# A change to a kernel

A Trainium2 kernel in Tile. Each change is traced through the code before it is run; then its result is given, and at the end why.

## The inputs

The reference program's inputs, by name, type and shape:

~~~text
x: float32 [4, 256, 256]
ctx_512: float32 [4, 64, 64]
g_xattn: float32 [4]
g_ffn: float32 [4]
L0_xattn_Wq: float32 [2048, 256]
L0_xattn_w_kc_q: float32 [16, 128, 192]
L0_xattn_w_kc_kv: float32 [16, 128, 64]
L0_xattn_W_qr: float32 [16, 192, 64]
L0_xattn_W_kr: float32 [16, 64, 64]
L0_xattn_Wo: float32 [256, 2048]
L0_ffn_gate_w: float32 [16, 256]
L0_ffn_gate_b: float32 [16]
L0_ffn_w1: float32 [16, 176, 256]
L0_ffn_b1: float32 [16, 176]
L0_ffn_w2: float32 [16, 256, 176]
L0_ffn_b2: float32 [16, 256]
L0_ffn_w3: float32 [16, 176, 256]
L0_ffn_b3: float32 [16, 176]
L0_ffn_ws1: float32 [352, 256]
L0_ffn_bs1: float32 [352]
L0_ffn_ws2: float32 [256, 352]
L0_ffn_bs2: float32 [256]
L0_ffn_ws3: float32 [352, 256]
L0_ffn_bs3: float32 [352]
L1_xattn_Wq: float32 [2048, 256]
L1_xattn_w_kc_q: float32 [16, 128, 192]
L1_xattn_w_kc_kv: float32 [16, 128, 64]
L1_xattn_W_qr: float32 [16, 192, 64]
L1_xattn_W_kr: float32 [16, 64, 64]
L1_xattn_Wo: float32 [256, 2048]
L1_ffn_w1: float32 [1024, 256]
L1_ffn_b1: float32 [1024]
L1_ffn_w2: float32 [256, 1024]
L1_ffn_b2: float32 [256]
L2_xattn_Wq: float32 [256, 256]
L2_xattn_Wkv_expand: float32 [512, 64]
L2_xattn_Wout: float32 [256, 256]
L2_ffn_weight: float32 [256, 256]
L2_ffn_bias: float32 [256]
L3_xattn_Wq: float32 [256, 256]
L3_xattn_Wkv_expand: float32 [512, 64]
L3_xattn_Wout: float32 [256, 256]
L3_ffn_gate_w: float32 [256, 8]
L3_ffn_w_gate_up: float32 [8, 256, 1024]
L3_ffn_w_down: float32 [8, 512, 256]
L3_ffn_shared_gate_up: float32 [256, 1024]
L3_ffn_shared_down: float32 [512, 256]
~~~

## The kernel

This version passes the check below. Parts that the changes do not touch are left out, as marked.

~~~python
from contextlib import ExitStack
import numpy as np
import concourse.bass as bass
import concourse.tile as tile
from concourse import mybir
from concourse.masks import make_identity
from concourse._compat import with_exitstack
F32 = mybir.dt.float32
BF16 = mybir.dt.bfloat16
F16 = mybir.dt.float16
I32 = mybir.dt.int32
U32 = mybir.dt.uint32
AF = mybir.ActivationFunctionType
ALU = mybir.AluOpType
AX = mybir.AxisListType
P = 128
B, S, D = 4, 256, 256
T = B * S
NT = T // P
TH = 512
NG = T // TH
TPG = TH // P
L, DC = 64, 64
NH, DK, CQ, CQH, R = 16, 128, 192, 96, 64
NP = NH // 2
NQ = NH // 4
# ... lines 27 to 30 left out
ROUND = 12582912.0
# ... lines 32 to 48 left out
C_SLOTS = 3
# ... lines 50 to 52 left out
def tile_flamingo(ctx: ExitStack, tc: tile.TileContext, a: dict, out: bass.AP):
    nc = tc.nc
    const = ctx.enter_context(tc.tile_pool(name="const", bufs=1))
    sb = ctx.enter_context(tc.tile_pool(name="sb", bufs=2))
    dram = ctx.enter_context(tc.tile_pool(name="dram", bufs=1, space=bass.MemoryType.DRAM))
    psum = ctx.enter_context(tc.tile_pool(name="psum", bufs=2, space=bass.MemoryType.PSUM))
    def ps_mm():
        return psum.tile([P, 512], F32, tag="mm", name="mm", bufs=4)
    def ps_wide():
        return psum.tile([P, 2, 512], F32, tag="wide", name="wide", bufs=2)
    def t4(shape, name, dtype=F32):
        return sb.tile(shape, dtype, tag="t4", name=name, bufs=6)
    def region(tag, cols, name):
        return sb.tile([P, cols], F32, tag=tag, name=name, bufs=1)
# ... lines 67 to 82 left out
    def small(shape, name, bufs=3):
        return sb.tile(shape, F32, tag=name, name=name, bufs=bufs)
    kept: dict = {}
    copies = [0]
    def evacuate(dst, src):
        copies[0] += 1
        if copies[0] % 2:
            nc.scalar.copy(dst, src)
        else:
            nc.vector.tensor_copy(dst, src)
    stream = const.tile([P, NT, D], F32, tag="x", name="x")
# ... lines 94 to 96 left out
        engine.dma_start(out=x[t], in_=a["x"][t * P : (t + 1) * P, :])
    for t in range(TPG):
        load_x(t, nc.scalar if t % 2 else nc.sync)
    ident = const.tile([P, P], F32, tag="ident", name="ident")
    make_identity(nc, ident)
    ones = const.tile([P, P], F32, tag="ones", name="ones")
# ... lines 103 to 105 left out
    def output_bias(name, src):
        c = const.tile([P, D], F32, tag="b2", name=name)
        nc.gpsimd.dma_start(out=c[: src.shape[0]], in_=src)
        return c
# ... lines 110 to 121 left out
    which = take(4)
    block = take(NB0)
# ... lines 124 to 131 left out
    before = take(P, left16)
# ... lines 133 to 140 left out
    tg = const.tile([P, 8], F32, tag="tg", name="tg")
# ... lines 142 to 172 left out
    at = [0, 0]
# ... lines 174 to 176 left out
            w = sb.tile([P, 2048], F32, tag="C", name=f"w_{name}", bufs=C_SLOTS)
# ... lines 178 to 180 left out
    def used(name):
        del loaded[name]
        at[1] += 1
        issue()
    def load_experts0(lo, hi):
        w = big[:, lo * W0 : hi * W0].rearrange("p (e n) -> p e n", n=W0)
        for name, parts, at, n in (("w13", P, 0, W0U), ("w2", FC0, W0U, 2 * D)):
# ... lines 188 to 191 left out
    def load_experts3(lo, hi, after=None):
# ... lines 193 to 223 left out
    context = sb.tile([P, 512], F32, tag="low", name="context", bufs=1)
    ctx2, kvr = (context[:, i * B * DC : (i + 1) * B * DC].rearrange("p (b d) -> p b d", b=B) for i in range(2))
    nc.sync.dma_start(out=ctx2.rearrange("p b d -> p (b d)"), in_=a["ctx"])
    b2_0 = const.tile([P, D], F32, tag="b2", name="b2_0")[:X0]
    nc.sync.dma_start(out=b2_0, in_=a["L0_b2"])
    def prepare():
        work = t4([P, 1024], "work")
        bd_v = work[:, : B * P].rearrange("p (b l) -> p b l", b=B)
        rot = work[:, B * P : B * (P + DC)].rearrange("p (b d) -> p b d", b=B)
        nc.gpsimd.memset(bd_v, 0.0)
        hd = DC // 2
        cos_k = ropek[:, 0:1, :].to_broadcast([P, B, DC])
        nc.vector.tensor_tensor(kvr, ctx2, cos_k, ALU.mult)
        for lo, hi in ((0, hd), (hd, 0)):
            sin_k = ropek[:, 1:2, lo : lo + hd].to_broadcast([P, B, hd])
            nc.vector.tensor_tensor(rot[:, :, lo : lo + hd], ctx2[:, :, hi : hi + hd], sin_k, ALU.mult)
        nc.vector.tensor_tensor(kvr, kvr, rot, ALU.add)
        yield
# ... lines 242 to 244 left out
        yield
        ps = ps_mm()
        for b in range(B):
            nc.tensor.transpose(ps[:, b * P : (b + 1) * P], bd_v[:, b, :], ident)
        nc.scalar.copy(bd_k.rearrange("p b l -> p (b l)"), ps)
        yield
        ps = ps_mm()
        for b in range(B):
            nc.tensor.transpose(ps[:DC, b * P : (b + 1) * P], ctx2[:, b, :], ident)
        nc.scalar.copy(ctxT.rearrange("d b j l -> d (b j l)"), ps[:DC, :])
        yield
        bias_t = sb.tile([P, 512], F32, tag="low", name="bias_t", bufs=1)[:96, : 2 * F0]
        nc.sync.dma_start(out=bias_t, in_=a["L0_b13"])
        nc.vector.tensor_copy(causal16, causal)
        nc.vector.tensor_copy(ident16, ident)
        nc.vector.tensor_copy(shared_is, shared_32)
        nc.vector.memset(ones16, 1.0)
        yield
        yield
        yield
        nc.vector.tensor_copy(bias_0, bias_t)
        for rows in (slice(32, 64), slice(64, 96), slice(64, 96)):
            nc.vector.tensor_tensor(bias_t[rows], bias_t[rows], bias_0[rows], ALU.subtract)
            nc.vector.tensor_copy(bias_0[rows], bias_t[rows])
            yield
        zeros = t4([P, 1024], "zeros")
        nc.gpsimd.memset(zeros, 0.0)
        for half in range(2):
            zeroed(sums0[1][half * TH : (half + 1) * TH], zeros)
        for sums in (*sums0, *sums3):
            zeroed(sums[T:], zeros)
        yield
    sums0 = [dram.tile([T + P, D], F32, tag=f"sums0{i}", name=f"sums0{i}") for i in range(2)]
    sums3 = [dram.tile([T + P, D], F32, tag="sums3", name="sums3")]
    def zeroed(rows, zeros):
        nc.sync.dma_start(out=rows.rearrange("(p r) d -> p (r d)", p=P), in_=zeros[:, : rows.shape[0] * D // P])
    def tiled(rows, layer):
        order = "(p t) d -> p t d" if layer == 0 else "(t p) d -> p t d"
        return rows[:T].rearrange(order, t=NT)
# ... lines 284 to 290 stand in the diff
            nc.vector.bn_stats(st, x[g * TPG + i])
            nc.vector.bn_aggr(mv[:, i, :], st)
        rstd = small([P, TPG], "rstd")
# ... lines 294 to 301 stand in the diff
            xn.append(n)
        return xn
    def transposed(tiles, dtype=F32):
        xT = sb.tile([P, 2, TH], dtype, tag="xT", name="xT", bufs=2)
        for c in range(2):
            ps = ps_mm()
            for i, n in enumerate(tiles):
                nc.tensor.transpose(ps[:, i * P : (i + 1) * P], n[:, c * P : (c + 1) * P], ident)
            evacuate(xT[:, c, :], ps)
        return xT
    def normalised():
        out = []
        for g in range(NG):
            xn = layernorm(g)
            out.append((transposed(xn), xn))
        return out
    def mm2(ps, w, xT):
        for c in range(2):
            nc.tensor.matmul(ps, w(c), xT[:, c, :], start=(c == 0), stop=(c == 1))
    def exponentials(e, src):
        groups, n = e.shape[1], e.shape[2]
        mx = sb.tile([P, 16], F32, tag="mx", name="mx", bufs=3)[:, :groups]
        nc.vector.tensor_reduce(mx, src, AX.X, ALU.max)
        nc.vector.tensor_tensor(e, src, mx.unsqueeze(2).to_broadcast([P, groups, n]), ALU.subtract)
        nc.scalar.activation(e, e, AF.Exp)
    def weights(e):
        groups, n = e.shape[1], e.shape[2]
        sm = sb.tile([P, 16], F32, tag="sm", name="sm", bufs=3)[:, :groups]
        nc.vector.tensor_reduce(sm, e, AX.X, ALU.add)
        nc.vector.reciprocal(sm, sm)
        nc.gpsimd.tensor_tensor(e, e, sm.unsqueeze(2).to_broadcast([P, groups, n]), ALU.mult)
# ... lines 333 to 335 left out
    def transposed_pairs(e):
        aT = t4([P, NP, P], "attnT")
        ev = e.rearrange("p h l -> p (h l)")
        for half in range(2):
            ps = ps_mm()
            for i in range(4):
                pr = half * 4 + i
                nc.tensor.transpose(ps[:, i * P : (i + 1) * P], ev[:, pr * P : (pr + 1) * P], ident)
            nc.scalar.copy(aT[:, half * 4 : half * 4 + 4, :].rearrange("p i t -> p (i t)"), ps)
# ... lines 345 to 353 stand in the diff
                gated_add(i - 3, outs.pop(i - 3)[:, :D], gate)
            if 1 <= i <= NT:
                weights(made[i - 1])
            if 2 <= i < NT + 2:
                outs[i - 2] = attend(i - 2, made.pop(i - 2))
    def in_turn(n, first, second):
        pending = None
        for i in range(n):
            made = first(i)
            if pending is not None:
# ... lines 364 to 366 left out
    def fold_scores0():
        wqk = region("wqk", 2048, "wqk0")
        wide = wqk[:, :1024].rearrange("p (f i s d) -> p f i s d", f=NQ, i=2, s=2)
        rest = wqk[:, 1024:1536].rearrange("p (f s d) -> p f s d", f=NQ, s=2)
        rT = w_rk0[:, : NP * CQ].rearrange("r (h q) -> r h q", h=NP)
        kT = w_rk0[:, NP * CQ :].rearrange("r (h d) -> r h d", h=NP)
        for f2 in range(NQ // 2):
            wides = [ps_mm() for _ in range(2)]
            rests = [ps_mm() for _ in range(2)]
            for f in range(2):
                for i in range(2):
                    for s in range(2):
                        h = (f2 * 2 + f) * 2 + i
                        for up in range(2):
                            rows = slice(up * R, (up + 1) * R)
                            at_ = ((f * 2 + i) * 2 + s) * DC
                            nc.tensor.matmul(
                                wides[up][rows, at_ : at_ + DC],
                                rT[rows, h, s * 64 : (s + 1) * 64],
                                kT[rows, h, :],
# ... lines 387 to 389 left out
            for f in range(2):
                for i in range(2):
                    for s in range(2):
                        h = (f2 * 2 + f) * 2 + i
                        for up in range(2):
                            rows = slice(up * R, (up + 1) * R)
                            lo, at_ = up * R + i * 32, (f * 2 + s) * DC
                            nc.tensor.matmul(
                                rests[up][lo : lo + 32, at_ : at_ + DC],
                                rT[rows, h, 128 + s * 32 : 128 + (s + 1) * 32],
                                kT[rows, h, :],
                                start=True,
                                stop=True,
                                tile_position=(up * R, lo),
                            )
            fs = slice(f2 * 2, f2 * 2 + 2)
            for up in range(2):
                rows = slice(up * R, (up + 1) * R)
                evacuate(wide[rows, fs].rearrange("p f i s d -> p (f i s d)"), wides[up][rows])
# ... lines 409 to 441 left out
    def fold_output(w_kv, parts):
        wvo = sb.tile([P, NP, D], F32, tag="wvo", name="wvo", bufs=1)
        kv = w_kv.rearrange("k (h d) -> k h d", h=NH)
        h0 = 0
        for part in parts:
            w_o, n, done = part()
# ... lines 448 to 478 left out
    def latent_attend(qcT, wvo, gate, swapped=False):
        vos: dict = {}
        def values(b):
# ... lines 482 to 497 left out
        def scores(t):
# ... lines 499 to 514 left out
        def attend(t, e):
# ... lines 516 to 521 left out
    def attention0(gate):
        xT = [transposed(layernorm(0))]
        fold_queries0(0)
        qcT = latents()
        ring = region("weff", 2048, "rotated").rearrange("p (i s t) -> p i s t", i=2, s=2)
# ... lines 527 to 551 left out
        def to_latent(f, g):
# ... lines 553 to 556 left out
            for s in range(2):
                for i in range(2):
                    half = i ^ g
# ... lines 560 to 570 left out
        def rest_to_latent(f):
            sums[f, 1] = [ps_mm() for _ in range(2)]
            qrs = [made.pop(6 * f + 2 + g) for g in range(NG)]
            for s in range(2):
                for g in range(NG):
                    for i in range(2):
                        for up in range(2):
                            lo, half = up * 64 + i * 32, i ^ g
# ... lines 579 to 621 left out
        wvo = at_once(output)
        for e in (0, 4, 8):
            load_experts0(e, e + 4)
        latent_attend(qcT, wvo, gate, swapped=True)
        load_experts0(12, 16)
    def fold1():
        w_qr = loaded["L1_qr"][:CQH].rearrange("q (s h r) -> q s h r", s=2, h=NH)
        inner = t4([P, NP, DK], "inner")
        for h8 in range(2):
            w_kcT = loaded[f"L1_qk{h8}"][:CQH].rearrange("q (h s k) -> q h s k", h=NP, s=2)
            ps = ps_mm()
            for i in range(4):
                for s in range(2):
                    for j in range(2):
                        nc.tensor.matmul(
                            ps[j * R : (j + 1) * R, i * DK : (i + 1) * DK],
                            w_qr[:, s, h8 * NP + 2 * i + j, :],
# ... lines 639 to 642 left out
            evacuate(inner[:, h8 * 4 : h8 * 4 + 4, :].rearrange("r i k -> r (i k)"), ps)
            used(f"L1_qk{h8}")
            yield
        used("L1_qr")
        w_kr = loaded["L1_kv"][:, NH * DC : NH * DC + NP * DC].rearrange("r (i d) -> r i d", i=NP)
        folded = t4([DK, NP, 2, DC], "folded")
        pss = [ps_mm() for _ in range(2)]
        for i in range(NP):
# ... lines 651 to 655 left out
        for j, ps in enumerate(pss):
            evacuate(folded[:, :, j, :], ps.rearrange("k (i d) -> k i d", i=NP))
        folded = folded.rearrange("k i j d -> k (i j) d")
        yield
        weff = region("weff", 2048, "weff").rearrange("p (c n) -> p c n", c=2)
        for h8 in range(2):
            w_q = loaded[f"L1_wq{h8}"].rearrange("k (h d) -> k h d", h=NP)
            for c in range(2):
                ps = ps_mm()
                for i in range(NP):
                    nc.tensor.matmul(
                        ps[:, i * DC : (i + 1) * DC],
                        w_q[:, i, c * P : (c + 1) * P],
                        folded[:, h8 * NP + i, :],
# ... lines 670 to 672 left out
                evacuate(weff[:, c, h8 * 512 : (h8 + 1) * 512], ps)
                if c:
                    used(f"L1_wq{h8}")
                yield
        wvo = yield from fold_output(loaded["L1_kv"][:, : NH * DC], streamed("L1_wo", 2048, NP))
        used("L1_kv")
        return weff, wvo
    def attention1(gate):
        weff, wvo = kept.pop("fold1")
        ternary = ternary1()
        qcT = latents()
        xT = [transposed(layernorm(0))]
        for g in range(NG):
            for pr in range(NP):
                if g == 0 and pr == NP // 2:
                    xT.append(transposed(layernorm(1)))
                ps = ps_mm()
                mm2(ps, lambda c: weff[:, c, pr * P : (pr + 1) * P], xT[g])
                evacuate(qcT[g][:, pr, :], ps)
                if len(xT) == NG:
                    next(ternary, None)
        for _ in ternary:
# ... lines 695 to 708 stand in the diff
                    kT[:, b : b + 1, :].to_broadcast([P, 4, L]),
                    which.unsqueeze(2).to_broadcast([P, 4, L]),
                    ALU.mult,
                )
        for b in range(B):
            ps = ps_mm()
            nc.tensor.matmul(
                ps[:, :D], ctxT[:, b].rearrange("d j l -> d (j l)"), w_kv[:, D : 2 * D], start=True, stop=True
            )
# ... lines 718 to 732 stand in the diff
            products.append(pss)
        for pss in products:
            q = sb.tile([P, 2, TH], F32, tag="xT", name="qT", bufs=2)
            for half, ps in enumerate(pss):
                nc.scalar.mul(q[:, half, :], ps, 0.25)
            qT.append(q)
        def scores(t):
            g, i = divmod(t, TPG)
            ps = ps_wide()
            masked = t % 2 == 0
            if masked:
                for a in range(2):
                    nc.tensor.matmul(
                        ps[:, a, :].rearrange("p (h l) -> p h l", l=L),
                        ident16,
                        causal16.unsqueeze(1).to_broadcast([P, 8, L]),
# ... lines 749 to 751 left out
            for half in range(2):
                for a in range(2):
                    rows = slice(a * L, (a + 1) * L)
                    nc.tensor.matmul(
                        ps[:, a, half * D : (half + 1) * D],
                        qT[g][rows, half, i * P : (i + 1) * P],
                        kbd[rows, half, t // 2].rearrange("p i l -> p (i l)"),
                        start=not masked,
                        stop=(half == 1 or not masked),
                    )
            e = t4([P, NH, L], "attn")
            src = ps.rearrange("p a (h l) -> p (a h) l", l=L)
            mx = small([P, NH], "mx")
            nc.vector.tensor_reduce(mx, src, AX.X, ALU.max)
            for a in range(2):
                nc.vector.tensor_tensor(
# ... lines 768 to 771 left out
                    .unsqueeze(3)
                    .to_broadcast([P, 2, 4, L]),
                    ALU.subtract,
# ... lines 775 to 777 left out
        def attend(t, e):
            aT = transposed_pairs(e)
            ps = ps_mm()
            for pr in range(NP):
                half, r = divmod(pr, 4)
                nc.tensor.matmul(
                    ps[r * 32 : (r + 1) * 32, half * P : (half + 1) * P],
                    vbd[:, t // 2, pr].rearrange("p j d -> p (j d)"),
                    aT[:, pr, :],
                    start=True,
                    stop=True,
                    tile_position=(0, r * 32),
                )
            cT = sb.tile([P, 2 * P], F32, tag="xn", name="ctxTok", bufs=6)
            nc.scalar.copy(cT, ps[:, : 2 * P])
            ps = ps_mm()
            for half in range(2):
                nc.tensor.matmul(
# ... lines 796 to 812 stand in the diff
            g, i = divmod(t, TPG)
            for c in range(2):
                nc.tensor.matmul(
                    lg[:, t * n : (t + 1) * n], xT[g][:, c, i * P : (i + 1) * P], w[:, c, :], start=(c == 0), stop=(c == 1)
                )
        probs = cut([P, NT, n])
        softmax_inplace(probs, lg[:, : NT * n].rearrange("p (t e) -> p t e", e=n))
        yield
        m = n + 8 - keep
        ranked = cut([P, NT, m])
        nc.vector.memset(ranked[:, :, n:], LOWEST)
        if bias is None:
            nc.vector.tensor_copy(ranked[:, :, :n], probs)
        else:
            nc.vector.tensor_tensor(
                ranked[:, :, :n], probs, bias.unsqueeze(1).to_broadcast([P, NT, n]), ALU.add
# ... lines 829 to 838 left out
        yield
        mask = cut([P, NT, n])
        nc.vector.tensor_tensor(mask, taken[:, :, :n], ranked[:, :, :n], ALU.not_equal)
        cw = sb.tile([P, NT, X0], F32, tag="cw", name="cw", bufs=1)[:, :, : n + extra]
        if extra:
            nc.gpsimd.memset(cw[:, :, n:], 1.0)
        nc.vector.tensor_tensor(cw[:, :, :n], mask, probs, ALU.mult)
        if bias is None:
            total = small([P, NT], "total", 1)
            nc.vector.tensor_reduce(total, top[:, :, :keep], AX.X, ALU.add)
            nc.vector.reciprocal(total, total)
            nc.vector.tensor_tensor(
                cw[:, :, :n], cw[:, :, :n], total.unsqueeze(2).to_broadcast([P, NT, n]), ALU.mult
            )
        gated = cut([P, NT, n])
        nc.vector.tensor_scalar(gated, cw[:, :, :n], gate, None, ALU.mult)
        yield
        return cw, gated, mask
    def placed(mask, n, keep, nb, stride, number, cut, keeping):
        order = [cut([P, NT, 8 + n]) for _ in range(2)]
# ... lines 859 to 864 left out
        ps = ps_mm()
        pos_ps = ps[:, : (NT + 1) * n].rearrange("p (t e) -> p t e", e=n)
        nc.tensor.matmul(pos_ps, before, m16, start=True, stop=False)
        for j in range(1, NT + 1):
            nc.tensor.matmul(pos_ps[:, j:, :], ones16, m16[:, : NT + 1 - j, :], start=False, stop=(j == NT))
        step, at = 1, 0
        while step < n:
            a_, b_ = order[at], order[1 - at]
            nc.vector.tensor_tensor(b_[:, :, 8:], a_[:, :, 8:], a_[:, :, 8 - step : 8 - step + n], ALU.add)
            step, at = 2 * step, 1 - at
# ... lines 875 to 883 left out
        first = cut([P, n])
# ... lines 885 to 913 left out
        hit = [cut([P, NT, P], F16) for _ in range(2)]
        val = [cut([P, NT, nb], F16) for _ in range(2)]
        ps = ps_mm()
        src = ps[:, :nb]
        for k in range(keep):
            h, v = hit[k % 2], val[k % 2]
            for t in range(NT):
                m = k * NT + t
                nc.vector.tensor_scalar(h[:, t, :], place, off[:, m : m + 1], None, ALU.is_equal)
                nc.vector.tensor_scalar(
                    v[:, t, :], block16[:, :nb], blk[:, m : m + 1], number[:, t : t + 1], ALU.is_equal, ALU.mult
# ... lines 925 to 933 left out
            yield
        none = cut([P, nb])
        scatter = keeping([P, nb], I32)
        gather = keeping([P, nb], I32)
        nc.vector.tensor_scalar(none, src, 0.0, spare, ALU.is_equal, ALU.mult)
        nc.vector.scalar_tensor_tensor(scatter, src, -1.0, none, ALU.add, ALU.add)
        nc.vector.tensor_scalar(gather, scatter, T - 1, None, ALU.bitwise_and)
        passed = own.rearrange("p k m -> p (k m)").bitcast(F16)[:, : nb * n].rearrange("p (b e) -> p b e", e=n)
        expert = keeping([P, nb])
        offset = keeping([1, nb], I32)
        used_blocks = keeping([1, 1], I32)
        nc.vector.tensor_copy(used_blocks, ends[0:1, n - 1 : n])
        nc.vector.tensor_tensor(
            passed,
            block[:, :nb].unsqueeze(2).to_broadcast([P, nb, n]),
            ends.unsqueeze(1).to_broadcast([P, nb, n]),
            ALU.is_ge,
        )
        nc.vector.tensor_reduce(expert, passed, AX.X, ALU.add)
        nc.vector.tensor_scalar(expert, expert, n - 1.0, None, ALU.min)
        nc.vector.tensor_scalar(offset, expert[0:1], float(stride), None, ALU.mult)
        return gather, scatter, expert, offset, used_blocks
    def stored(normal, layer, n):
        xd = dram.tile([T, D + n], F32, tag=f"xd{layer}", name=f"xd{layer}")
        for g, xn in enumerate(normal):
            for i, n in enumerate(xn):
                t = g * TPG + i
                nc.sync.dma_start(out=tiled(xd, layer)[:, t, :D], in_=n)
        return xd
    def with_weights(xd, layer, gated):
        nc.sync.dma_start(out=tiled(xd, layer)[:, :, D:], in_=gated)
    class Experts:
        def __init__(self, route, xd, n, nb, stride, width, chunk, sums, w, bias, hTs, between, rows, hot, room):
            self.gather, self.scatter, self.expert, self.offset, self.used = route
            self.xd, self.experts, self.nb, self.stride = xd, n, nb, stride
            self.width, self.chunk, self.n = width, chunk, width // chunk
            self.sums, self.w, self.bias, self.hTs = sums, w, bias, hTs
            self.between = between
            self.rows, self.hot, self.room = rows, hot, room
            self.held: list = []
            self.hits: dict = {}
            self.ring = [sb.tile([P, 4, D], F32, tag="xT", name="ring", bufs=2) for _ in range(2)]
            self.weight: dict = {}
            self.xs: dict = {}
            self.at: dict = {}
            self.st: dict = {}
        def fetch(self, b):
            xs = sb.tile([P, D + self.experts], F32, tag="xn", name="xs", bufs=6)
            nc.gpsimd.indirect_dma_start(
                out=xs,
                out_offset=None,
                in_=self.xd,
                in_offset=bass.IndirectOffsetOnAxis(ap=self.gather[:, b : b + 1].bitcast(U32), axis=0),
            )
            self.xs[b] = xs
        def turn(self, b):
            st = t4([P, 1024], "blk")
            ps = ps_mm()
            for c in range(2):
                nc.tensor.transpose(ps[:, c * P : (c + 1) * P], self.xs[b][:, c * P : (c + 1) * P], ident)
            nc.vector.tensor_copy(st[:, :D], ps[:, :D])
            n = self.experts
            own = small([P, E0], "own")
            w = self.weight[b] = small([P, 1], "weight", 4)
            nc.vector.scalar_tensor_tensor(
# ... lines 999 to 1001 left out
                self.xs.pop(b)[:, D:],
                ALU.is_equal,
                ALU.mult,
# ... lines 1005 to 1007 left out
            self.at[b] = nc.tensor.value_load(
                self.offset[0:1, b : b + 1], min_val=0, max_val=self.stride * (self.w.shape[1] // self.stride - 1)
            )
        def up(self, b):
# ... lines 1012 to 1014 left out
            if self.bias is not None:
                nc.tensor.matmul(
                    ps[:, 0, : 2 * n], self.bias[1][:, b : b + 1].to_broadcast([96, P]), self.bias[0], start=True, stop=False
# ... lines 1018 to 1026 left out
                gate, lin = ps[:, 0, :n], ps[:, 0, n : 2 * n]
            else:
# ... lines 1029 to 1037 left out
                gate, lin = ps[:, 0, :n], ps[:, 1, :n]
            nc.scalar.activation(s, gate, AF.Silu)
            self.weighted = nc.vector.scalar_tensor_tensor(s, lin, self.weight.pop(b), s, ALU.mult, ALU.mult)
        def turn_hidden(self, b):
            st, f = self.st[b], self.chunk
            ps = ps_mm()
            for j in range(self.n):
                nc.tensor.transpose(ps[:f, j * P : (j + 1) * P], st[:, D + j * f : D + (j + 1) * f], ident)
            hT = self.hTs(st, b)
            nc.scalar.copy(hT, ps[:f, : self.n * P])
            self.st[b] = st, hT
        def down(self, b):
            (st, hT), r = self.st.pop(b), self.at.pop(b) + 4 * self.width
            ps = ps_mm()
            for j in range(self.n):
                nc.tensor.matmul(
                    ps[:, :D],
                    hT[:, j * P : (j + 1) * P],
                    self.w[: self.chunk, bass.ds(r + j * D, D)],
# ... lines 1057 to 1075 stand in the diff
                out_offset=bass.IndirectOffsetOnAxis(ap=self.scatter[:, b : b + 1].bitcast(U32), axis=0),
                in_=y,
                in_offset=None,
                compute_op=ALU.add,
            )
        def hit(self, b, room, after=None):
            base, step = self.rows
            row, at = small([P, 1], "row"), small([P, NT], "at")
            copied = nc.vector.tensor_copy(row, self.scatter[:, b : b + 1])
            if after is not None:
                behind(copied, after)
            nc.vector.tensor_scalar(at, base, row, -1.0 / step, ALU.subtract, ALU.mult)
            for h, first in room:
                n = h.shape[1]
                nc.vector.tensor_tensor(
                    h,
                    place.unsqueeze(1).to_broadcast([P, n, P]),
                    at[:, first : first + n].unsqueeze(2).to_broadcast([P, n, P]),
# ... lines 1094 to 1101 stand in the diff
                        h = next(h[:, u - v, :] for h, v in hits if v <= u < v + h.shape[1])
                        at = (u - t) * D
                        nc.tensor.matmul(ps[:, at : at + D], h, y, start=(i == 0), stop=(i == len(held) - 1))
                two = stream[:, t : t + 2, :]
                nc.vector.tensor_tensor(two, ps.rearrange("p (u d) -> p u d", u=2), two, ALU.add)
# ... lines 1107 to 1121 stand in the diff
                b = last - self.hot + (i - last // 2) // 5
                if last == self.sure and i >= last // 2 and i % 5 == last // 2 % 5 and b < last:
                    self.hits[b] = self.hit(b, self.room(b), self.weighted)
                if i < last:
                    self.turn(i)
                if i >= first + 2:
                    self.turn_hidden(i - 2)
                if first < i <= last:
                    self.up(i - 1)
                if i >= first + 2:
                    self.down(i - 2)
                between(i)
    def behind(later, sooner):
        tc.add_manual_dep(
            later.ins,
            sooner.ins.name,
            mybir.DependencyInfo(mybir.DependencyClass.NoSync, mybir.DependencyReason.DATA),
            reason="not sooner",
        )
    def in_three(n, first, second, third):
        for i in range(n + 2):
            for k, f in enumerate((first, second, third)):
                if 0 <= i - k < n:
                    f(i - k)
    def ffn0(gate):
        normal = normalised()
        xT = [xt for xt, _ in normal]
        xd = stored([xn for _, xn in normal], 0, E0)
# ... lines 1150 to 1152 left out
        def routing():
            cw, gated, mask = yield from chosen(xT, gate0, E0, K0, gate0_b, gate, 2, cut)
            route.append(cw)
            with_weights(xd, 0, gated)
            route.append((yield from placed(mask, E0, K0, NB0, W0, number0, cut, places)))
        steps = routing()
        next(steps)
        s13 = loaded["L0_s13"][:, : 2 * W0U].rearrange("p (j c n) -> p j c n", j=2, c=2)
        s2 = loaded["L0_s2"][:FC0, :1024].rearrange("p (j f o) -> p j f o", j=2, f=2)
        held: dict = {}
        def up(t):
            g, i = divmod(t, TPG)
            ps = ps_wide()
            for j in range(2):
                nc.tensor.matmul(
                    ps[:, j, : 2 * F0], shared_is[:, j : j + 1].to_broadcast([96, P]), bias_0, start=True, stop=False
                )
            for c in range(2):
                for j in range(2):
                    nc.tensor.matmul(
                        ps[:, j, : 2 * F0], xT[g][:, c, i * P : (i + 1) * P], s13[:, j, c, :], start=False, stop=(c == 1)
                    )
            st = t4([P, 1024], "shared")
            s = st[:, : 2 * F0].rearrange("p (j f) -> p j f", j=2)
            nc.scalar.activation(s, ps[:, :, :F0], AF.Silu)
            nc.vector.tensor_tensor(s, ps[:, :, F0 : 2 * F0], s, ALU.mult)
# ... lines 1179 to 1195 left out
            cwT = sb.tile([P, D], F32, tag="xn", name="cwT", bufs=6)[:X0, :P]
# ... lines 1197 to 1200 left out
        for _ in steps:
# ... lines 1202 to 1220 left out
        added, hits = [], []
# ... lines 1222 to 1233 left out
        def room(b):
# ... lines 1235 to 1239 left out
            most = sb.tile([P, 768], F32, tag="hits", name="hits", bufs=1)
            rest = sb.tile([P, 512], F32, tag="low", name="hits", bufs=1)[:, :D]
            return [(h.rearrange("p (t q) -> p t q", q=P), t) for h, t in ((most, 0), (rest, 6))]
        rows = block[:, :NT], float(NT)
# ... lines 1244 to 1247 left out
        kept["fold1"] = ended[0]
        load_experts3(0, EARLY3, added[-1])
    def ffn3(gate):
        normal = normalised()
        xT = [xt for xt, _ in normal]
        xd = stored([xn for _, xn in normal], 3, E3)
        cut = Carver(*(region(tag, 2048, "scratch3") for tag in ("weff", "wqk")))
        route: list = []
        def routing():
            _, gated, mask = yield from chosen(xT, gate3, E3, K3, None, gate, 0, cut)
            with_weights(xd, 3, gated)
            route.append((yield from placed(mask, E3, K3, NB3, W3, number3, cut, cut)))
        steps = routing()
        next(steps)
        gu = loaded["L3_sgu"].rearrange("p (c k n) -> p c k n", c=2, k=2)
        dn = loaded["L3_sd"][:, :1024].rearrange("p (f o) -> p f o", f=4)
        held: dict = {}
        def up(t):
            g, i = divmod(t, TPG)
            ps = ps_wide()
            for c in range(2):
                for k in range(2):
                    nc.tensor.matmul(
                        ps[:, k, :], xT[g][:, c, i * P : (i + 1) * P], gu[:, c, k, :], start=(c == 0), stop=(c == 1)
                    )
            st = t4([P, 1024], "shared")
            s = st[:, :F3]
            nc.scalar.activation(s, ps[:, 0, :], AF.Silu)
            nc.vector.tensor_tensor(s, ps[:, 1, :], s, ALU.mult)
            held[t] = st
            next(steps, None)
        def turn(t):
            ps = ps_mm()
            for j in range(4):
                nc.tensor.transpose(ps[:, j * P : (j + 1) * P], held[t][:, j * P : (j + 1) * P], ident)
            nc.scalar.copy(held[t][:, 512:], ps)
            next(steps, None)
        def down(t):
            hT = held.pop(t)[:, 512:]
            ps = ps_mm()
            for j in range(4):
                nc.tensor.matmul(ps[:, :D], hT[:, j * P : (j + 1) * P], dn[:, j, :], start=(j == 0), stop=(j == 3))
            gated_add(t, ps[:, :D], gate)
        in_three(NT, up, turn, down)
        for _ in steps:
            pass
        used("L3_sgu")
        used("L3_sd")
        keep_rows(sums3[0], 3)
        hidden = region("wvo", 2048, "hidden3")
# ... lines 1298 to 1306 stand in the diff
            engine.dma_start(out=out[rows].rearrange("(t p) d -> p t d", p=P), in_=stream[:, t : t + 2, :])
        hits = sb.tile([P, 2048], F32, tag="C", name="hits", bufs=C_SLOTS)
        def room(b):
            at = (b - SURE3 + HOT3) * 1024
            return [(hits[:, at : at + 1024].rearrange("p (t q) -> p t q", t=NT), 0)]
        moe = Experts(
            route[0],
            xd,
            E3,
            NB3,
# ... lines 1317 to 1319 left out
            sums3,
# ... lines 1321 to 1328 left out
        moe.run(SURE3, collect, done)
    def ternary(k):
        return loaded[f"L1_w{k}"][:, :1024].bitcast(BF16)
    def three_terms(terms, v, rest):
        nc.scalar.copy(terms[0], v)
        nc.gpsimd.tensor_tensor(rest, v, terms[0], ALU.subtract)
        nc.vector.tensor_copy(terms[1], rest)
        nc.vector.tensor_tensor(terms[2], rest, terms[1], ALU.subtract)
    def ternary1():
        n = D * 1024
        sums = small([P, 2], "sums", 1)
        for k in range(2):
            part = small([P, 16], "part", 2)
            for i in range(4):
                done = nc.vector.tensor_reduce(
                    part[:, i * 4 : (i + 1) * 4],
                    loaded[f"L1_w{k + 1}"][:, i * 512 : (i + 1) * 512].rearrange("p (a b) -> p a b", a=4),
                    AX.X,
                    ALU.add,
                    apply_absolute_value=True,
                )
                behind(done, kept["normal"])
                yield
            nc.vector.tensor_reduce(sums[:, k : k + 1], part, AX.X, ALU.add)
        ps = ps_mm()
        nc.tensor.matmul(ps[:, :2], ones, sums, start=True, stop=True)
        thr = small([P, 2], "thr", 1)
        nthr = small([P, 2], "nthr", 1)
        nc.vector.tensor_scalar(thr, ps[:, :2], 1.0 / n, 0.7, ALU.mult, ALU.mult)
        nc.vector.tensor_scalar(nthr, thr, -1.0, None, ALU.mult)
        for k in range(2):
            for i in range(4):
                v = loaded[f"L1_w{k + 1}"][:, i * 512 : (i + 1) * 512]
                low = sb.tile([P, 512], F32, tag="low", name="low", bufs=1)
# ... lines 1363 to 1367 left out
    def ffn1(gate):
        b2_1 = output_bias("b2_1", a["L1_b2"].partition_broadcast(P))
# ... lines 1370 to 1372 left out
        def inputs(g):
            two = sb.tile([P, 2, 2, TH], BF16, tag="xT", name="xT", bufs=2)
            more = t4([P, 1024], "more")
            third = more[:, :512].bitcast(BF16).rearrange("p (c t) -> p c t", c=2)
            xn = layernorm(g)
            for c in range(2):
                ps = ps_mm()
                for i, n in enumerate(xn):
                    nc.tensor.transpose(ps[:, i * P : (i + 1) * P], n[:, c * P : (c + 1) * P], ident)
                rest = more[:, 512:]
                nc.scalar.copy(two[:, 0, c, :], ps)
                nc.vector.tensor_tensor(rest, ps, two[:, 0, c, :], ALU.subtract)
                nc.scalar.copy(two[:, 1, c, :], rest)
                nc.vector.tensor_tensor(third[:, c, :], rest, two[:, 1, c, :], ALU.subtract)
            return two[:, 0], two[:, 1], third
        xT = [inputs(0)]
        def up(g):
            for f2 in range(4):
                if g == 0 and f2 == 2:
                    xT.append(inputs(1))
                h = t4([P, 2, TH], "h")
                for j in range(2):
                    f = 2 * f2 + j
                    ps = ps_mm()
                    for k, term in enumerate(xT[g]):
# ... lines 1398 to 1405 left out
                    nc.scalar.activation(h[:, j, :], ps, AF.Gelu, bias=b1_1[:, f : f + 1])
                three_terms([hidden[:, g, k, 2 * f2 : 2 * f2 + 2, :] for k in range(3)], h, h)
            return hidden[:, g]
        def down(g, terms):
            for i in range(TPG):
# ... lines 1411 to 1415 left out
                            terms[:, k, f, i * P : (i + 1) * P],
                            w2[:, f, :],
                            start=(f == 0 and k == 0),
                            stop=(f == 7 and k == 2),
                        )
                y = sb.tile([P, D], F32, tag="xn", name="y", bufs=6)
                nc.vector.tensor_tensor(y, ps[:, :D], b2_1, ALU.add)
                gated_add(g * TPG + i, y, gate)
        in_turn(NG, up, down)
# ... lines 1425 to 1462 stand in the diff
                nc.vector.tensor_reduce(xs[:, i : i + 1], n, AX.X, ALU.max, apply_absolute_value=True)
# ... lines 1464 to 1481 stand in the diff
        attention1,
        ffn1,
        lambda gate: keyed(2, gate),
        ffn2,
        lambda gate: keyed(3, gate),
        ffn3,
# ... lines 1488 to 1493 stand in the diff
    inv = f32(1.0) / np.power(f32(10000.0), np.arange(0, dim, 2, dtype=f32) / f32(dim))
    f = np.arange(length, dtype=f32)[:, None] * inv[None, :].astype(f32)
    return np.repeat(np.sin(f), 2, axis=-1), np.repeat(np.cos(f), 2, axis=-1)
def _halves(w):
    return w.reshape(2, P, -1).transpose(1, 0, 2).reshape(P, -1)
def _layout(i):
    a = {
        "x": i["x"].reshape(T, D),
        "ctx": np.tile(i["ctx_512"].transpose(1, 0, 2).reshape(L, -1), (2, 1)),
# ... lines 1503 to 1511 left out
    for n in (0, 1):
# ... lines 1513 to 1524 left out
        if n == 0:
            a["L0_rk"], a["L0_kv"], a["L0_wo"] = rk, kv, wo
            wq = w["Wq"].reshape(NQ, 4, DK, D).transpose(0, 2, 1, 3).reshape(NQ, DK, -1)
            kc = w["w_kc_q"].reshape(NQ, 4, DK, CQ).transpose(0, 2, 1, 3).reshape(NQ, DK, -1)
            a["L0_qk"] = np.concatenate([wq, kc], axis=2)
        else:
            a["L1_qr"] = w["W_qr"].reshape(NH, 2, CQH, R).transpose(2, 1, 0, 3).reshape(CQH, -1)
            kr = w["W_kr"].reshape(NP, 2, DC, R).transpose(1, 3, 0, 2).reshape(2 * R, -1)
# ... lines 1533 to 1563 left out
def _fixed(i, ropek):
# ... lines 1565 to 1588 left out
    def beside(parts, dtype):
# ... lines 1590 to 1607 left out
~~~

## The check

Each version is built for the chip and then run in the instruction-level simulator with its race detector on. The run must end, and the outputs must be finite and agree with the reference within bounds. A version can fail by a data race, a semaphore race, a deadlock, NaN or inf, wrong values, a read of memory that it has not written, or a refusal by the build. The simulator fills memory that was never written with NaN and refuses most reads of bytes that still belong to an earlier tile. Tile gives a tile its slot at its first write; tiles of one tag take their slots in the order in which the code first writes them, while other ready work may be reordered; a deadlock over slots is found when the kernel is built.

## Change 1, to the kernel above

~~~diff
--- before.py
+++ after.py
@@ -284,7 +284,7 @@
     def keep_rows(sums, layer):
         for t in range(NT):
             nc.sync.dma_start(out=tiled(sums, layer)[:, t, :], in_=x[t])
-    def layernorm(g):
+    def layernorm(g, scalar=False):
         mv = small([P, TPG, 2], "mv")
         for i in range(TPG):
             st = small([P, 6], "st")
@@ -294,8 +294,15 @@
         nc.scalar.activation(rstd, mv[:, :, 1], AF.Sqrt, bias=eps)
         nc.vector.reciprocal(rstd, rstd)
         xn = []
+        if scalar:
+            shift = small([P, TPG], "shift")
+            nc.vector.scalar_tensor_tensor(shift, mv[:, :, 0], -1.0, rstd, ALU.mult, ALU.mult)
         for i in range(TPG):
             n = sb.tile([P, D], F32, tag="xn", name="xn", bufs=6)
+            if scalar:
+                nc.scalar.activation(n, x[g * TPG + i], AF.Identity, bias=shift[:, i : i + 1], scale=rstd[:, i : i + 1])
+                xn.append(n)
+                continue
             kept["normal"] = nc.vector.tensor_scalar(
                 n, x[g * TPG + i], mv[:, i, 0:1], rstd[:, i : i + 1], ALU.subtract, ALU.mult
             )
@@ -345,9 +352,10 @@
         return aT
     def gated_add(t, ps, gate):
         nc.vector.scalar_tensor_tensor(x[t], ps, gate, x[t], ALU.mult, ALU.add)
-    def in_flight(scores, attend, gate):
+    def in_flight(scores, attend, gate, beside=iter(())):
         made, outs = {}, {}
         for i in range(NT + 3):
+            next(beside, None)
             if i < NT:
                 made[i] = scores(i)
             if i >= 3:
@@ -695,14 +703,22 @@
             pass
         latent_attend(qcT, wvo, gate)
     def keys_values(layer, kbd, vbd):
+        kept[layer] = kbd, vbd = (
+            kbd.rearrange("p (h b i l) -> p h b i l", h=2, b=B, i=4),
+            vbd.rearrange("p (b r j d) -> p b r j d", b=B, r=NP, j=2),
+        )
         w_kv = loaded[f"L{layer}"][:DC, 1024:1536]
         nc.gpsimd.memset(vbd, 0.0)
-        kbd = kbd.rearrange("p (h b i l) -> p h b i l", h=2, b=B, i=4)
-        vbd = vbd.rearrange("p (b r j d) -> p b r j d", b=B, r=NP, j=2)
+        yield
         for half in range(2):
             ps = ps_mm()
             kT = ps[:, : B * L].rearrange("p (b l) -> p b l", b=B)
             nc.tensor.matmul(kT, w_kv[:, half * P : (half + 1) * P], ctxT[:, :, 0, :], start=True, stop=True)
+            if layer == 3:
+                for i in range(4):
+                    nc.scalar.mul(kbd[:, half, :, i, :], kT, which[:, i : i + 1])
+                yield
+                continue
             for b in range(B):
                 nc.vector.tensor_tensor(
                     kbd[:, half, b],
@@ -718,15 +734,19 @@
             psv = ps[:, :D].rearrange("p (r j d) -> p r j d", r=NP, j=2)
             for j in range(2):
                 rows = slice(j * L, (j + 1) * L)
-                evacuate(vbd[rows, b, :, j, :], psv[rows, :, j, :])
-        return kbd, vbd
-    def attention23(layer, gate, kbd, vbd):
+                if layer == 3:
+                    nc.scalar.copy(vbd[rows, b, :, j, :], psv[rows, :, j, :])
+                else:
+                    evacuate(vbd[rows, b, :, j, :], psv[rows, :, j, :])
+            yield
+    def attention23(layer, gate, beside):
+        kbd, vbd = kept.pop(layer)
         w = loaded[f"L{layer}"]
         w_q = w[:, :512].rearrange("p (c o) -> p c o", c=2)
         w_o = w[:, 512:1024].rearrange("p (c o) -> p c o", c=2)
         products, qT = [], []
         for g in range(NG):
-            xT = transposed(layernorm(g))
+            xT = transposed(layernorm(g, layer == 3))
             pss = [ps_mm() for _ in range(2)]
             for half, ps in enumerate(pss):
                 mm2(ps, lambda c: w_q[:, c, half * P : (half + 1) * P], xT)
@@ -796,17 +816,19 @@
                     ps[:, :D], cT[:, half * P : (half + 1) * P], w_o[:, half, :], start=(half == 0), stop=(half == 1)
                 )
             return ps
-        in_flight(scores, attend, gate)
+        in_flight(scores, attend, gate, beside)
         if layer == 3:
             used("L3")
     def keyed(layer, gate):
+        beside = iter(())
         if layer == 2:
             values = region("wqk", 2048, "values")
-            kept[2] = keys_values(2, region("weff", 2048, "kbd2"), values[:, :1024])
-            kept["values"] = values[:, 1024:]
-        attention23(layer, gate, *kept.pop(layer))
-        if layer == 2:
-            kept[3] = keys_values(3, region("wvo", 2048, "kbd3"), kept.pop("values"))
+            for _ in keys_values(2, region("weff", 2048, "kbd2"), values[:, :1024]):
+                pass
+            beside = keys_values(3, region("wvo", 2048, "kbd3"), values[:, 1024:])
+        attention23(layer, gate, beside)
+        for _ in beside:
+            pass
     def chosen(xT, w, n, keep, bias, gate, extra, cut):
         lg = ps_mm()
         for t in range(NT):
@@ -1057,19 +1079,13 @@
                     start=(j == 0),
                     stop=(j == self.n - 1),
                 )
-            r = min(b, self.sure) % 8
-            y = self.ring[r // 4][:, r % 4, :]
+            y = self.ring[b // 4 % 2][:, b % 4, :]
             if b % 2:
                 nc.vector.tensor_copy(y, ps[:, :D])
             else:
                 nc.scalar.copy(y, ps[:, :D])
             if b in self.hits:
                 self.held.append((self.hits.pop(b), y))
-                return
-            if b >= self.sure:
-                for t in range(0, NT, 2):
-                    h = sb.tile([P, D], F32, tag="xn", name="hit", bufs=6)
-                    self.add([(self.hit(b, [(h.rearrange("p (t q) -> p t q", t=2), t)]), y)], t, t + 2)
                 return
             nc.gpsimd.indirect_dma_start(
                 out=self.sums[b % len(self.sums)],
@@ -1094,8 +1110,8 @@
                     ALU.is_equal,
                 )
             return room
-        def add(self, held, lo=0, hi=NT, done=lambda t: None):
-            for t in range(lo, hi, 2):
+        def add(self, held, done):
+            for t in range(0, NT, 2):
                 ps = ps_mm()
                 for u in (t, t + 1):
                     for i, (hits, y) in enumerate(held):
@@ -1107,15 +1123,16 @@
                 done(t)
         def run(self, sure, collect, done=lambda t: None):
             self.sure = sure
+            for b in range(4):
+                self.fetch(b)
+            used = nc.values_load(self.used, min_val=0, max_val=self.nb)
+            with tc.If(used > sure):
+                self.fetch(sure)
+                self.blocks(sure, self.nb, lambda i: None, 1)
             self.blocks(0, sure, self.between, 4)
             collect()
-            used = nc.values_load(self.used, min_val=0, max_val=self.nb)
-            with tc.If(used > sure):
-                self.blocks(sure, self.nb, lambda i: None, 1)
-            self.add(self.held, done=done)
+            self.add(self.held, done)
         def blocks(self, first, last, between, ahead):
-            for b in range(first, min(first + ahead, last)):
-                self.fetch(b)
             for i in range(first, last + 2):
                 if i + ahead < last:
                     self.fetch(i + ahead)
@@ -1298,9 +1315,8 @@
         def hTs(st, b):
             return hidden[:, (b % 4) * 512 : (b % 4 + 1) * 512]
         def collect():
-            for t in range(NT):
-                engine = nc.scalar if t % 2 else nc.sync
-                engine.dma_start(out=x[t], in_=tiled(sums3[0], 3)[:, t, :])
+            for t in range(0, NT, 2):
+                nc.sync.dma_start(out=stream[:, t : t + 2, :], in_=tiled(sums3[0], 3)[:, t : t + 2, :])
         def done(t):
             engine = nc.scalar if t % 4 else nc.sync
             rows = slice(t * P, (t + 2) * P)
@@ -1425,38 +1441,39 @@
         used("L1_w1")
         used("L1_w2")
         load_experts3(EARLY3, E3)
-    def quantised(q, v, inv):
-        nc.vector.tensor_scalar(q, v, inv, ROUND, ALU.mult, ALU.add)
-        nc.vector.tensor_scalar(q, q, ROUND, 127.0, ALU.subtract, ALU.min)
-        nc.vector.tensor_scalar(q, q, -128.0, None, ALU.max)
-    def ffn2(gate):
-        bias_2 = output_bias("bias_2", a["L2_bias"].partition_broadcast(P))
+    def weights2(gate):
         w = loaded["L2"][:, 1536:2048].rearrange("p (c d) -> p c d", c=2)
         ws = small([P, 2], "ws", 1)
         inv = small([P, 2], "wsi", 1)
-        nc.vector.tensor_reduce(ws, w, AX.X, ALU.max, apply_absolute_value=True)
+        largest = nc.vector.tensor_reduce(ws, w, AX.X, ALU.max, apply_absolute_value=True)
+        behind(largest, kept["normal"])
         nc.vector.tensor_scalar(ws, ws, 1e-8, 1.0 / 127.0, ALU.max, ALU.mult)
         nc.vector.reciprocal(inv, ws)
         wq = t4([P, 2, D], "wq")
-        diag = t4([P, 2, P], "diag")
         for c in range(2):
-            quantised(wq[:, c, :], w[:, c, :], inv[:, c : c + 1])
-            nc.vector.tensor_scalar(diag[:, c, :], ident, ws[:, c : c + 1], None, ALU.mult)
-        used("L2")
-        wqT = t4([P, 2, D], "wqT", BF16)
+            q = wq[:, c, :]
+            nc.vector.tensor_scalar(q, w[:, c, :], inv[:, c : c + 1], ROUND, ALU.mult, ALU.add)
+            nc.vector.tensor_scalar(q, q, ROUND, 127.0, ALU.subtract, ALU.min)
+            nc.vector.tensor_scalar(q, q, -128.0, ws[:, c : c + 1], ALU.max, ALU.mult)
+        nc.vector.tensor_scalar(wq, wq, gate, None, ALU.mult)
+        wqT = sb.tile([P, 768], F32, tag="hits", name="wqT", bufs=1)[:, :512].rearrange("p (d o) -> p d o", d=2)
         ps = ps_mm()
         for d in range(2):
             for c in range(2):
                 nc.tensor.transpose(
                     ps[:, d * D + c * P : d * D + (c + 1) * P], wq[:, c, d * P : (d + 1) * P], ident
                 )
-        evacuate(wqT.rearrange("p d o -> p (d o)"), ps)
-        wsb = t4([P, D], "wsb")
-        ps = ps_mm()
-        nc.tensor.matmul(ps[:, :D], ones, diag.rearrange("p c o -> p (c o)"), start=True, stop=True)
-        evacuate(wsb, ps[:, :D])
+        nc.scalar.copy(wqT.rearrange("p d o -> p (d o)"), ps)
+        return wqT
+    def ffn2(gate):
+        bias_2 = output_bias("bias_2", a["L2_bias"].partition_broadcast(P))
+        used("L2")
+        wqT = kept.pop("weights2")
+        nc.gpsimd.tensor_tensor(bias_2, bias_2, gate.to_broadcast([P, D]), ALU.mult)
         for g in range(NG):
-            xn = layernorm(g)
+            xn = layernorm(g, True)
+            tiles = stream[:, g * TPG : (g + 1) * TPG, :]
+            nc.gpsimd.tensor_tensor(tiles, tiles, bias_2.unsqueeze(1).to_broadcast([P, TPG, D]), ALU.add)
             xs = small([P, TPG], "xs")
             xi = small([P, TPG], "xi")
             for i, n in enumerate(xn):
@@ -1464,18 +1481,16 @@
             nc.vector.tensor_scalar(xs, xs, 1.0 / 127.0, 1e-12, ALU.mult, ALU.max)
             nc.vector.reciprocal(xi, xs)
             for i, n in enumerate(xn):
-                quantised(n, n, xi[:, i : i + 1])
-            xqT = transposed(xn, BF16)
+                nc.vector.tensor_scalar(n, n, xi[:, i : i + 1], 127.0, ALU.mult, ALU.min)
+                nc.vector.tensor_scalar(n, n, ROUND, ROUND, ALU.add, ALU.subtract)
+            xqT = transposed(xn)
             for i in range(TPG):
                 ps = ps_mm()
                 for d in range(2):
                     nc.tensor.matmul(
                         ps[:, :D], xqT[:, d, i * P : (i + 1) * P], wqT[:, d, :], start=(d == 0), stop=(d == 1)
                     )
-                y = sb.tile([P, D], F32, tag="xn", name="y", bufs=6)
-                nc.vector.scalar_tensor_tensor(y, ps[:, :D], xs[:, i : i + 1], wsb, ALU.mult, ALU.mult)
-                nc.vector.tensor_tensor(y, y, bias_2, ALU.add)
-                gated_add(g * TPG + i, y, gate)
+                gated_add(g * TPG + i, ps[:, :D], xs[:, i : i + 1])
     steps = [
         attention0,
         ffn0,
@@ -1488,6 +1503,8 @@
     ]
     for i, step in enumerate(steps):
         k = 4 * (i % 2) + i // 2
+        if step is ffn1:
+            kept["weights2"] = weights2(tg[:, 6:7])
         step(tg[:, k : k + 1])
 def _rope(length, dim):
     f32 = np.float32
~~~

### Trace

1. The hunks, in order.
- `layernorm(g, scalar)`: new tile `shift`, ScalarE Identity writes `n` (tag `xn`, `bufs=6`).
- `in_flight`: `next(beside, None)` once per trip.
- `keys_values`: now a generator; layer 3 writes `kbd` with `nc.scalar.mul` and `vbd` with `nc.scalar.copy`; tag `mm`.
- `attention23`, `keyed`: layer 3 keys (`kbd3`, tag `wvo`) are made inside layer 2's loop.
- `down`: ring index `b // 4 % 2`, `b % 4`; the `b >= self.sure` branch is removed, so overflow blocks scatter into `sums`.
- `add`: loses `lo`, `hi`.
- `run`, `blocks`: `fetch(0..3)` (tag `xn`) and the `tc.If` move ahead of the sure blocks.
- `collect` of ffn3: four DMAs of two tiles on `nc.sync`.
- `weights2`, `ffn2`: weights dequantised and gated, `wqT` in tag `hits`, bias added to `stream`, fp32 matmul.
- Main loop: `weights2(tg[:, 6:7])` runs before `ffn1`.

2. Slots of `xn` at the new `run`. NT = 8, TPG = 4. `for b in range(4): self.fetch(b)` first-writes four `xs` tiles. Their last reader is `self.xs.pop(b)[:, D:]` in `turn(b)`, called from `self.blocks(0, sure, self.between, 4)`, after the `If`. An `If` body is scheduled as one unit, with nothing from outside interleaved, so four of six slots stay taken throughout and two remain.

3. Do two slots carry the body? Let s = sure. `self.fetch(sure)` takes slot 5. Trip i = s: `fetch(s+1)` takes slot 6, `turn(s)` reads `xs[s]` for the last time. Trip s+1: `fetch(s+2)` waits on the release of `xs[s]`, whose readers were issued in trip s; `turn(s+1)`, `up(s)`. Trip s+2: `fetch(s+3)` takes the slot of `xs[s+1]`. Trip nb-1: `i + ahead < last` is false, no fetch. At most two are live. The `hit` tiles of tag `xn` went with the removed branch, so `down` adds none. The earlier `xn` tiles of `normal` end at the DMAs of `stored`, before the `If`. With `ahead` = 1 the count is exactly 6 of 6 and no cycle forms.

4. Prefetch after its removal from `blocks`. The sure pass has 0 to 3 from `run` and fetches `i + 4` at trip i; trip 0 holds 0 to 4, five tiles. The overflow pass has its own `self.fetch(sure)`. Every `turn(i)` finds `self.xs[i]`.

5. The ring. `self.ring` is two `[P, 4, D]` tiles, made in `__init__`. Before, the sure blocks wrote them first, outside any branch. Now `down(sure)` in the `If` is the ring's first write, and `down(0)` onward write its tiles outside. Is any byte read after a skipped body without a write? Each `y` is written by `tensor_copy` or `scalar.copy` just before its scatter or its entry in `self.held`. Held `y` belong to the last `hot` sure blocks, and no later `down` follows them now, which is why `min(b, self.sure)` could go. A reused position b, b+8 is a rewrite of one tile after its scatter's read, a tracked dependency. How the builder and simulator treat a slot first written in a skipped branch, the Trainium skill does not say. The same holds for `hidden` (`hTs`), rewritten by `nc.scalar.copy(hT, ...)` before each read. The `xT` slots are free by then: the transposes' readers, routing and the shared expert, precede `run`.

6. Overflow scatters. `self.hits` is filled only under `last == self.sure`; in the body `last` is `nb`, so every overflow block goes to `indirect_dma_start` with `compute_op=ALU.add`. The Trainium skill, DMA: Bandwidth & Descriptors, warns that an accumulating DMA loses another write to the same bytes unless its semaphore is waited on. All go to the pool tile `self.sums[b % len(self.sums)]`, so Tile orders them. The sums are filled first: `keep_rows(sums3[0], 3)` precedes `moe.run`; the layer 0 counterpart is in lines left out. `collect()` now follows both passes and picks the additions up. Padding rows use `spare`, beyond the `rows[:T]` that `tiled` reads, if its omitted definition says so.

7. `collect`: `stream[:, t:t+2, :]` and `tiled(...)[:, t:t+2, :]` are both `[128, 2, 256]`; t = 0, 2, 4, 6 covers all eight tiles.

8. `beside`. `kept[layer] = kbd, vbd = (...)` stores the pair and unpacks it. For layer 3 the body starts at the first `next`, trip 0 of layer 2's `in_flight`; `kept.pop(3)` comes two steps later. Yields: 1 + 2 + 4 = 7, within 11 trips. Each yield follows the evacuation of its `mm` tile. Inside `in_flight`, `outs[i-2]` lives until `gated_add` of the next trip, so `mm` holds that tile plus one from `beside`, within 4. `kbd[:, half, :, i, :]` and `kT` are both `[128, 4, 64]`, and i = 0..3 with both halves fills 2048 columns. The memset covers `values[:, 1024:]`, disjoint from layer 2's half.

9. Is `loaded["L3"]` present that early? Tag `C` has three slots. `ffn1` ends with `used("L1_w1")` and `used("L1_w2")`, each calling `issue()`; `L2` must already hold the third slot from step 10, so `L3` gets a freed one before `keyed(2)`. The slot of `wvo` is free: the layer 1 `wvo` ends with `attention1`, and no printed line of layer 2 attention uses that tag.

10. `weights2` before `ffn1` reads `loaded["L2"]`. At that point `fold1` weights have been `used`, leaving `L1_w1`, `L1_w2` and one slot; the old code read `L3` before `used("L2")`, so the order runs one ahead. `issue` itself is left out. `wqT` takes tag `hits` (`bufs=1`) after ffn0's `most` tile and lives to `ffn2`; ffn3's `hits` tile has tag `C`. `tg[:, 6:7]`: `ffn2` is i = 5, k = 4 + 2 = 6, matching. `behind(largest, kept["normal"])` points at an instruction of `attention1`, already issued.

11. Arithmetic. `ps[p, d*256 + c*128 + q] = wq[q, c, d*128 + p]`, so `wqT[p, d, o]` carries row scale `ws[o]` and the gate. The update is x + gate·bias + xs·Σ xq·wq·ws·gate, the old expression regrouped in fp32. `min(127)` before rounding equals it after; scaled values reach about -127, so the dropped -128 clamp never acts. The GpSimd add into `tiles` follows the reads of `layernorm(g, True)` as a tracked write on `stream`, all in SBUF. `x·rstd - mean·rstd` differs from the old form by rounding only, which can move a rare quantised value by one step of max/127 before weight and gate.

12. ScalarE operands: fp32 `[P, 1]` pointers for `scale` and `bias`; the Trainium skill, ScalarE: Activation LUTs, allows both and lists identity in every table set. No tag's slots grow, and the only new tag is that of the small `shift`.

13. Weighing. No printed line yields a certain fault. The riskiest new access is `fetch` inside the `If` with four `xn` slots pinned; `self.blocks(sure, self.nb, lambda i: None, 1)` closes it at two live tiles. Next come the ring's first write in a branch and the early `loaded["L2"]`, both resting on unprinted behaviour. The forecast is a pass, with moderate confidence.

Verdict before the run: it passes the check (chance of passing: 62 in 100).

### Result

The version deadlocked.

~~~text
DeadlockException: Deadlock detected!
Tile bias_2_6080 (needed by I-6081, InstDMACopy from kernel.py::108) is waiting for a slot of tag 'b2' of pool 'const' (bufs=1); all of that tag's slots are held by b2_1_5080.
Tile w_L1_qk1_2426 (needed by I-2427, InstDMACopy from kernel.py::144) is waiting for a slot of tag 'C' of pool 'sb' (bufs=3); all of that tag's slots are held by w_L1_kv_2327, w_L1_qk0_2329, w_L1_qr_646.
Tile xs_1899 (needed by I-1898, BassTileConditionalBlock from kernel.py::1129) is waiting for a slot of tag 'xn' of pool 'sb' (bufs=6); only 4 of that tag's slots are held (by xs_1868, xs_1872, xs_1876, xs_1880), but this control-flow block can't start until as many are free as its body uses.
If the tiles on a line above must be live at the same time, raise bufs= for their tag or give some of them another tag.
  line 1621, in kernel: with tile.TileContext(nc) as tc:
~~~

## Trying a fix

The third line of the message is the root: block I-1898, the `tc.If` of `run`, needs `xs_1899`, its body's first `xs`. Of the six `xn` slots four are held, by `xs_1868` to `xs_1880`: the new `for b in range(4): self.fetch(b)` ahead of the `If`. Their last reader is `turn(0)` to `turn(3)`, after the `If`, so they cannot free. Two slots remain, fewer than the body uses: liveness of two inside it does not lower what the block must find free. The `C` and `b2` waits belong to later code, whose holders are likely freed only past this block. A repair must leave no outer `xs` pinned across the block. Fetching after the `If` serves both layers, without space for another tag.

~~~diff
--- before.py
+++ after.py
@@ -1124,10 +1124,10 @@
         def run(self, sure, collect, done=lambda t: None):
             self.sure = sure
-            for b in range(4):
-                self.fetch(b)
             used = nc.values_load(self.used, min_val=0, max_val=self.nb)
             with tc.If(used > sure):
                 self.fetch(sure)
                 self.blocks(sure, self.nb, lambda i: None, 1)
+            for b in range(4):
+                self.fetch(b)
             self.blocks(0, sure, self.between, 4)
             collect()
~~~

The message names only the four prefetched `xs` as holders of `xn`; moved behind the `If`, they leave all six slots free for its body. The sure pass still finds blocks 0 to 3 fetched, and five live tiles fit in six. Overflow blocks still run first. The remaining risk is a fault that the deadlock hid: the ring first written in a branch, a slot of another tag, or the new arithmetic. A pass is the likelier outcome. Chance of passing: 76 in 100.

The patched version passed the check.

The pass confirms that, with the four prefetches behind the `If`, its body finds the slots it needs, and that no hidden fault fails the check. It does not tell how many slots the body uses, nor whether the branch was taken; the patched version was not run on a chip. The patch cures the fault, giving up only the prefetch of blocks 0 to 3 before the branch. The try's "must leave no outer `xs` pinned" is too strict: a larger `bufs` for `xn`, or a separate tag for those tiles, could keep that prefetch where space allows.

## Why change 1 failed

The deciding rule comes from the message itself: where no tile of a tag that the body uses holds a slot beforehand, as here for `xn`, a control-flow block starts only when as many slots of that tag are free as its body uses. A tile held across the block lowers the number of free slots for the block's whole length. Before the change the `If` came after the sure pass, in which `turn` had read every `xs` for the last time, so no outer `xs` was held when the block was to start.

On a chip. The build stops while the instructions are being ordered, so no program exists and nothing reaches a chip.

The trace in hindsight. Step 2 set up the fault: slots pinned across a block that is scheduled as one unit. Step 3 dismissed it with "At most two are live" and "the count is exactly 6 of 6 and no cycle forms". It assumed without checking that the body may enter with two free slots and recycle them. `self.fetch(sure)` and `self.fetch(i + ahead)` create one `xn` tile for each block from `sure` to `nb - 1`, all inside the `If`; that total was not counted. Following the fetches trip by trip measured live tiles, not the slots that have to be free at entry. Step 13 named this access as the riskiest and closed it with the same measure. The fears of steps 5 and 10, the ring first written in a branch and the early `loaded["L2"]`, did not stop the patched version.

To carry over. When a change leaves tiles written ahead of a control-flow block such as a `tc.If`, not used in its body, and last read after it, subtract those held slots from `bufs` and compare the remainder with the slots of that tag the body uses, not with the number of tiles live at once inside it. Where the slots used cannot be read off, counting the tiles that the body uses, up to `bufs`, is the cautious measure.
